# A change to a kernel

A Trainium2 kernel in raw Bass. Each change is traced through the code before it is run; then its result is given, and at the end why.

## The inputs

The reference program's inputs, by name, type and shape:

~~~text
x: float32 [32, 64, 512]
ctx_4096: float32 [32, 64, 512]
mask_BxSxS2_ff0: float32 [32, 64, 64]
g_xattn: float32 [1]
g_ffn: float32 [1]
L0_xattn_wq: float32 [512, 4096]
L0_xattn_wk: float32 [512, 1024]
L0_xattn_wv: float32 [512, 1024]
L0_xattn_wo: float32 [4096, 512]
L0_ffn_route_w: float32 [8, 512]
L0_ffn_A: float32 [8, 16, 512]
L0_ffn_Bw: float32 [8, 512, 16]
~~~

## The kernel

This version passes the check below. Parts that the changes do not touch are left out, as marked.

~~~python
from contextlib import ExitStack
import numpy as np
import concourse.bass as bass
from concourse import mybir
from concourse.alu_op_type import AluOpType as ALU
F32 = mybir.dt.float32
F32R = mybir.dt.float32r
ACT = mybir.ActivationFunctionType
AX = mybir.AxisListType
P = 128
BATCH, SEQ, DM = 32, 64, 512
HEADS, KV_HEADS, DH = 32, 8, 128
# ... lines 13 to 15 left out
KT = DM // P
GROUP = HEADS // KV_HEADS
HALVES, CHUNKS, SUBS = 2, 2, 2
ALL_CHUNKS = HALVES * CHUNKS
CHUNK = BATCH * SEQ // ALL_CHUNKS
CHUNK_TILES = CHUNK // P
HALF_TILES = CHUNKS * CHUNK_TILES
TILES = HALVES * HALF_TILES
CHUNK_SEQS = CHUNK // SEQ
SUB_SEQS = CHUNK_SEQS // SUBS
PAIRS = SUB_SEQS // 2
HEAD_PAIRS = GROUP // 2
ER = EXPERTS * RANK
ROUTED = EXPERTS + ER
GROUPS = HALVES * KV_HEADS
UNITS = GROUPS * CHUNKS
STEPS = UNITS * SUBS
HALF_STEPS = STEPS // 2
WIDE = STEPS - 4
ROWS = HEAD_PAIRS * SUB_SEQS
# ... lines 36 to 42 stand in the diff
COS, SIN, IDENT, RANKS = 0, SEQ, 2 * SEQ, 2 * SEQ + P
TABLE = RANKS + EXPERTS
V_PARTS = [(ch, tt) for ch in range(2) for tt in range(CHUNK_TILES)]
def keys_of(i):
    return [("k", i, h) for h in range(KV_HEADS)]
def values_of(i):
    return [("v", i, part) for part in range(len(V_PARTS))]
JOBS = [*keys_of(0), *values_of(0), *keys_of(1), *values_of(1), *values_of(2), *values_of(3), *keys_of(3), *keys_of(2)]
JOB_NO = {job: n for n, job in enumerate(JOBS)}
K_NO = {job: n for n, job in enumerate(j for j in JOBS if j[0] == "k")}
V_NO = {job: n for n, job in enumerate(j for j in JOBS if j[0] == "v")}
K_JOBS = len(K_NO)
VALUES_MADE = JOB_NO[values_of(3)[-1]] + 1
KEYS_3_MADE = JOB_NO[keys_of(3)[-1]] + 1
FIRST = [("wk", 0)] + [("ctx", 0, kt) for kt in range(KT)] + [("wk", 1)]
BEFORE_JOBS = len(FIRST)
SPLITS_BESIDE = {n: [("wk", n + 2)] for n in range(KV_HEADS - 2)}
for _kt in range(KT):
    SPLITS_BESIDE.setdefault(3 + _kt, []).append(("wv", _kt, 0))
    SPLITS_BESIDE.setdefault(7 + _kt, []).append(("wv", _kt, 1))
# ... lines 63 to 69 stand in the diff
FETCH_BESIDE = {}
for _n in sorted(SPLITS_BESIDE):
    for _w in SPLITS_BESIDE[_n]:
        if _w in FIRST[AT_ONCE:]:
            FETCH_BESIDE.setdefault(max(_n - 4, 0) if _n < 20 else _n - 8, []).append(_w)
X_PAIRS = [[("x", half, tt, c) for c in range(CHUNKS)] for half in range(HALVES) for tt in range(CHUNK_TILES)]
X_BESIDE = {8: 4, 11: 5, 13: 6, 16: 7, 32: 0, 35: 1, 38: 2, 41: 3}
X_COMBINE, X_TURN, X_PLACES = 1, 4, 3
X_ORDER = list(X_BESIDE.values())
X_NO = {pair: n for n, pair in enumerate(X_ORDER)}
X_FETCH = [6, 8, 9] + [n + X_TURN + 1 for n in list(X_BESIDE)[:-X_PLACES]]
RING = [("wo", n) for n in range(HEADS)]
RING_NO = {w: n for n, w in enumerate(RING)}
FIRST_NO = {w: n for n, w in enumerate(FIRST)}
SPLIT_NO = {w: n for n, w in enumerate(w for w in FIRST + RING)}
def low_on_vector(w):
    if w[0] == "wo":
        return w[1] < GROUP or w[1] % GROUP == 3
    return w[0] in ("ctx", "wk") or (w[0] == "wv" and w[2] == 1 and w[1] >= 2)
LOW_NO = {}
for _v in (True, False):
    LOW_NO.update({w: n for n, w in enumerate(w for w in FIRST + RING if low_on_vector(w) == _v)})
# ... lines 92 to 94 left out
PIECE_OF = {A: i for i, (first, n) in enumerate(PIECES) for A in range(first, first + n)}
# ... lines 96 to 114 left out
def sums_of(k):
    early, middle, late = products_of(k)
    done = [i for b, i in early]
    after = [i for b, i in late]
    b = (early or [(0, 0)])[0][0]
    return ([(b, j) for j, s in enumerate(SUMS) if s[1] in done], [(b, j) for j, s in enumerate(SUMS) if s[1] in after])
def ropes_of(k):
    early, late = sums_of(k)
    pending = sums_of(k - 1)[1] if k else [(1, 3)]
    pending = [q for q in pending if q[1] == 3]
    rest = [q for q in late if q[1] != 3]
    if len(early) == 2:
        return early[:1], early[1:], rest
    return pending, early, rest
Q_AFTER = {50: [(0, 0), (0, 1)], 51: [(0, 2)], 52: [(0, 3)], 53: [(0, 4), (0, 5)], 55: [(0, 6)],
# ... lines 130 to 135 stand in the diff
_blocks = []
for _G in range(GROUPS):
    for _hp in range(HEAD_PAIRS):
        if _G and _hp == 1:
            _free += [(Q_SLOT[_G - 1, h, 0], (_G - 1, 0)) for h in range(HEAD_PAIRS)]
        for _c in range(CHUNKS):
            _s, _user = _free.pop(0)
# ... lines 143 to 147 left out
for _n, _job in enumerate(JOBS):
# ... lines 149 to 153 left out
ROPE_NO = {rope: n for n, rope in enumerate(ROPES)}
# ... lines 155 to 157 left out
for _e in range(0, HALF_TILES, 2):
    _k = 30 + _e // 2
    place(_k, 3, "turn", _e)
    place(_k, 3, "turn", _e + 1)
    place(_k, 4, "route", _e)
    place(_k, 4, "route", _e + 1)
    place(_k, 6, "turn weighted", _e)
    place(_k, 6, "turn weighted", _e + 1)
# ... lines 166 to 172 left out
NORMS = [x for n in sorted(X_BESIDE) for x in X_PAIRS[X_BESIDE[n]]]
NORMS += [("expert", t) for t in range(TILES)]
NORM_NO = {norm: n for n, norm in enumerate(NORMS)}
def wo_late(k):
    G, r = divmod(k, 4)
    lot = [[GROUP * G + 2, GROUP * G + 3] if G else [], [GROUP * G + 4], [GROUP * G + 5], []][r]
    return [n for n in lot if n < HEADS] if G < KV_HEADS else []
def build(nc, x, ctx_T, mask, g_attn, g_ffn, wq, wk, wv, wo, routed_w, lora_b, table, out):
# ... lines 181 to 185 left out
    v_kept = nc.dram_tensor("v_kept", (ALL_CHUNKS, KV_HEADS, 2, P, CHUNK_TILES, DH), F32, kind="Internal").ap()
    wq_kept = nc.dram_tensor("wq_kept", (HEAD_PAIRS_ALL, P, BLOCKS, 2, 2, DH), F32, kind="Internal").ap()
    xB_kept = nc.dram_tensor("xB_kept", (BLOCKS, P, 2, 2, CHUNK), F32, kind="Internal").ap()
    wo_kept = nc.dram_tensor("wo_kept", (HEADS, P, 2, DM), F32, kind="Internal").ap()
    with ExitStack() as stack:
        def bank(name):
            return stack.enter_context(nc.psum_tensor(name, [P, 512], F32))
        def sem(name):
            return stack.enter_context(nc.semaphore(name))
        def sb_at(offset, name, shape, dt=F32):
            return nc.alloc_sbuf_tensor_at(name, shape, dt, offset=offset)
        xB = sb_at(2048, "xB", [P, BLOCKS, 2, 2, CHUNK], F32R)
        near_raw = sb_at(2048, "near_raw", [P, NEAR, 512])
        base = 2048 + 57344
        wv_s = sb_at(base, "wv_s", [P, 2, KT, KV_HEADS * DH], F32R)
        ctxT = [sb_at(base + 32768 + 16384 * i, f"ctxT{i}", [P, 2, KT, CHUNK], F32R) for i in range(2)]
        wk_s = sb_at(base + 65536, "wk_s", [P, KV_HEADS, 2, KT, DH], F32R)
        vst = sb_at(base + 98304, "vst", [P, VST, 2, 512], F32R)
        kst = sb_at(base + 114688, "kst", [P, KST, CHUNK])
        wq_s = sb_at(base, "wq_s", [P, 2, BLOCKS, 2, 2, DH], F32R)
        k_r = sb_at(base + 28672, "k_r", [P, 2, CHUNK])
        acc = sb_at(base + 32768, "acc", [P, HALF_TILES, DM])
        wo_s = [sb_at(base + place, f"wo_s{i}", [P, 2, DM], F32R)
                for i, place in enumerate((49152, 53248, 57344, 61440, 86016, 114688))]
# ... lines 210 to 231 stand in the diff
        tab = sb("tab", [P, TABLE])
        routedT = sb("routedT", [P, KT, ROUTED])
        lora_bT = sb("lora_bT", [P, DM])
        gates = sb("gates", [P, 2])
        gates_t = sb("gates_t", [P, 2])
        stats = sb("stats", [P, 4, 6])
        moments = sb("moments", [P, 4, 2])
        var_eps = sb("var_eps", [P, 4])
        rstd = sb("rstd", [P, 4])
        power = sb("power", [P, 1])
        neg_max = sb("neg_max", [P, 2, ROWS])
        row_sum = sb("row_sum", [P, 2, ROWS])
        row_inv = sb("row_inv", [P, 2, ROWS])
        top = sb("top", [P, 2, 2 + 2 * EXPERTS])
        assert cursor[0] <= 229344
        proj = [bank(f"proj{i}") for i in range(3)]
        small, score, turned = bank("small"), bank("score"), bank("turned")
        attn = [bank("attn0"), bank("attn1")]
        kv_banks = [score, turned] + attn
        table_in, gates_in, routed_in = sem("table_in"), sem("gates_in"), sem("routed_in")
        mask_in = [sem(f"mask_in{c}") for c in range(CHUNKS)]
        acc_in = [sem(f"acc_in{t}") for t in range(HALF_TILES)]
        x_in = [sem(f"x_in{i}") for i in range(X_PLACES)]
        first_in = [sem(f"first_in{i}") for i in range(len(FIRST))]
        xB_moved = [sem(f"xB_moved{i}") for i in range(BLOCKS)]
        raw_in = [sem(f"raw_in{i}") for i in range(RAW)]
        wq_raw_in = [sem(f"wq_raw_in{i}") for i in range(2)]
        wq_in = [sem(f"wq_in{i}") for i in range(2)]
        wo_in = [sem(f"wo_in{i}") for i in range(WO_SLOTS)]
        k_in = [sem(f"k_in{i}") for i in range(2)]
        v_in = [sem(f"v_in{i}") for i in range(2)]
        k_stored = [sem(f"k_stored{i}") for i in range(KST)]
        v_stored = [sem(f"v_stored{i}") for i in range(VST)]
        wq_stored = [sem(f"wq_stored{i}") for i in range(2)]
        wo_stored = [sem(f"wo_stored{i}") for i in range(WO_SLOTS)]
        stored = [sem(f"stored{t}") for t in range(HALF_TILES)]
        made, x_turned, produced, scored = sem("made"), sem("x_turned"), sem("produced"), sem("scored")
        probs_turned, values_used, out_projected = sem("probs_turned"), sem("values_used"), sem("out_projected")
        x1_turned, routed, weighted_turned, mixed = sem("x1_turned"), sem("routed"), sem("weighted_turned"), sem("mixed")
        gates_ready, x_high, raw_high, wq_high = sem("gates_ready"), sem("x_high"), sem("raw_high"), sem("wq_high")
        shifted, exponentials, probs_high, v_high = sem("shifted"), sem("exponentials"), sem("probs_high"), sem("v_high")
        copied, out_high = sem("copied"), sem("out_high")
        x1_copied, weighted_copied = sem("x1_copied"), sem("weighted_copied")
        raw_low_v, x_low, q_summed = sem("raw_low_v"), sem("x_low"), sem("q_summed")
        ln_stats, ln_moments, ln_var, ln_done = sem("ln_stats"), sem("ln_moments"), sem("ln_var"), sem("ln_done")
        times_cos, rope_added, masked, max_found = sem("times_cos"), sem("rope_added"), sem("masked"), sem("max_found")
        summed, inverted, probs_low, v_low = sem("summed"), sem("inverted"), sem("probs_low"), sem("v_low")
# ... lines 279 to 284 stand in the diff
        ident = tab[:, IDENT:IDENT + P]
        def raw_place(w):
            if w in RING_NO:
                return raw[:, RING_NO[w] % RAW, :]
            n = FIRST_NO[w]
# ... lines 290 to 296 stand in the diff
            if w[0] == "x":
                return x_in[x_number(w) % X_PLACES], 16 * CHUNKS * (x_number(w) // X_PLACES + 1)
            if w in FIRST_NO:
                return first_in[FIRST_NO[w]], 16
            return raw_in[RING_NO[w] % RAW], 16 * (RING_NO[w] // RAW + 1)
        def lows_made(w):
            return (raw_low_v if low_on_vector(w) else raw_low_g), LOW_NO[w] + 1
        def raw_source(w):
# ... lines 305 to 310 left out
            if w[0] == "wo":
                return wo[w[1] * DH:(w[1] + 1) * DH, :]
            return x_tiles[w[1] * HALF_TILES + w[3] * CHUNK_TILES + w[2]]
        def raw_halves(w):
# ... lines 315 to 317 left out
            if w[0] == "wk":
                return *(wk_s[:, w[1], part] for part in range(2)), here.rearrange("p (k n) -> p k n", k=KT)
            if w[0] == "wv":
                return *(wv_s[:, part, w[1], w[2] * 512:(w[2] + 1) * 512] for part in range(2)), here
            return wo_s[w[1] % WO_SLOTS][:, 0], wo_s[w[1] % WO_SLOTS][:, 1], here
        def wq_halves(b, piece):
            first, blocks = PIECES[piece]
            here = wq_s[:, b % 2, first:first + blocks]
            if piece == 0:
                src = wq_raw[:, b % 2, :, 0:DH].rearrange("p (b k) n -> p b k n", b=2)
            elif piece == 1:
                src = wq_raw[:, b % 2, 2:4, DH:2 * DH].unsqueeze(1)
            else:
                src = combined[:, first - S2:first - S2 + 2]
            return here[:, :, 0], here[:, :, 1], src
# ... lines 333 to 338 left out
        def expert_place(t):
            return late_s[:, t % 2, :] if t >= HALF_TILES and t % 4 >= 2 else expert_s[:, t % 2, :]
        def expert_banks(t):
            if t >= HALF_TILES:
                work = (score, turned) if t >= TILES - 2 else (small, proj[2])
                return proj[t % 2], work[t % 2]
            return (turned, score)[t % 2], (small, score)[t % 2]
        def by_seq(ap):
            return ap.rearrange("p (b s) -> p b s", s=SEQ)
        def rotated(r):
            return rot[:, r % 2, :]
        def chunk_of(u):
            G, c = divmod(u, CHUNKS)
            return G, c, (G // KV_HEADS) * CHUNKS + c
        def x_split(pair):
            tt = pair % CHUNK_TILES
            cols = slice(tt * P, (tt + 1) * P)
            for i, b in enumerate(proj):
                yield b[:, :].rearrange("p (b k t) -> p b k t", b=2, k=2), [
                    xB[:, 2 * i:2 * i + 2, part, :, cols] for part in range(2)]
            yield small[:, 0:2 * P].rearrange("p (b k t) -> p b k t", b=1, k=2), [
                xB[:, 6:7, part, :, cols] for part in range(2)]
        block = stack.enter_context(nc.Block())
        @block.sync
        def _(e):
            def fetch_raw(n):
                w = RING[n]
                if n >= RAW:
                    e.wait_ge(*lows_made(RING[n - RAW]))
                else:
                    e.wait_ge(x_turned, 4 * len(X_PAIRS))
                e.dma_start(raw_place(w), raw_source(w)).then_inc(raw_in[n % RAW], 16)
            def fetch_x(no):
                if no >= X_PLACES:
                    e.wait_ge(x_turned, 4 * (no - X_PLACES) + 4)
                for w in X_PAIRS[X_ORDER[no]]:
                    e.dma_start(x_place(w), raw_source(w)).then_inc(x_in[no % X_PLACES], 16)
# ... lines 376 to 384 left out
            def store_job(job):
# ... lines 386 to 390 left out
                else:
# ... lines 392 to 394 left out
                    for part in range(2):
                        e.dma_start(v_kept[i, 4 * ch:4 * ch + 4, part, :, tt, :].rearrange("g r d -> r g d"),
                                    vst[:, n % VST, part, :].rearrange("p (g d) -> p g d", g=4).bitcast(F32)).then_inc(
                                        v_stored[n % VST], 16)
            def fetch_mask(index):
                c = index % CHUNKS
                if index >= CHUNKS:
                    e.wait_ge(masked, 4 * (KV_HEADS - 1) + 2 * c + 2)
                e.dma_start(mask_sb[:, c], mask[index]).then_inc(mask_in[c], 16)
# ... lines 404 to 412 left out
            def fetch_keys(u):
                G, c, index = chunk_of(u)
                g = G % KV_HEADS
                if u >= 2:
                    e.wait_ge(scored, SUBS * (u - 1))
                if G < KV_HEADS:
                    n = K_NO["k", index, g]
                    e.wait_ge(k_stored[n % KST], 16 * (n // KST + 1))
                elif g == 0:
                    for slot in range(KST):
                        e.wait_ge(k_stored[slot], 16 * K_JOBS // KST)
                e.dma_start(k_r[:, u % 2, :], k_kept[g, index]).then_inc(k_in[u % 2], 16)
            def fetch_values(u):
# ... lines 426 to 432 stand in the diff
                for twin in range(2):
                    for part in range(2):
# ... lines 435 to 440 stand in the diff
            def fetch_wo(n):
                G, h = divmod(n - WO_SLOTS, GROUP)
                e.wait_ge(out_projected, GROUP * (2 * (4 * G + 3) + 1) + h + 1)
                m = n % HEADS
                e.wait_ge(wo_stored[m % WO_SLOTS], 16 * (m // WO_SLOTS + 1))
                if n - WO_SLOTS < HEADS:
# ... lines 447 to 455 left out
            def fetch_first(w):
                e.dma_start(raw_place(w).rearrange("p (k n) -> p k n", k=KT) if w[0] == "wk" else raw_place(w),
                            raw_source(w)).then_inc(first_in[FIRST_NO[w]], 16)
            def store_xB(B):
                e.wait_ge(x_low, 4 * CHUNK_TILES)
                e.dma_start(xB_kept[B].rearrange("p h k n -> p (h k n)"),
                            xB[:, B].rearrange("p h k n -> p (h k n)").bitcast(F32)).then_inc(xB_moved[B], 16)
            def fetch_xB(i):
                B = PRODUCTS[i][1]
                e.wait_ge(produced, BLOCKS * (HEAD_PAIRS_ALL - 1) + i + 1)
                e.wait_ge(xB_moved[B], 16)
                e.dma_start(xB[:, B].rearrange("p h k n -> p (h k n)").bitcast(F32),
                            xB_kept[B].rearrange("p h k n -> p (h k n)")).then_inc(xB_moved[B], 16)
            for w in FIRST[:BEFORE_JOBS]:
                fetch_first(w)
# ... lines 471 to 477 stand in the diff
                        fetch_x(no)
                if n == 48:
                    for i in range(RAW):
                        fetch_raw(i)
                for w in FETCH_BESIDE.get(n, ()):
                    fetch_first(w)
                if n == 12:
                    for c in range(CHUNKS):
                        fetch_mask(c)
                    for i, g in enumerate((g_attn, g_ffn)):
# ... lines 488 to 496 left out
                if n == 40:
                    e.wait_ge(*lows_made(("ctx", 3, KT - 1)))
                    fetch_wq_raw(0)
                    fetch_wq_raw(1)
                if n in (54, 58):
                    fetch_wq_raw(2 + (n - 54) // 4)
                if n in (51, 55):
                    store_wq((n - 51) // 4)
                if n == 50:
# ... lines 506 to 511 stand in the diff
                    fetch_values(1)
            for n in range(KT):
                store_wo(n)
            e.wait_ge(made, len(JOBS))
            for t in range(HALF_TILES):
                fetch_acc(0, t)
            store_job(JOBS[-1])
            store_wq(2)
            for k in range(STEPS + 1):
                for n in wo_late(k - 1) if k else ():
                    store_wo(n)
                done = KT + sum(len(wo_late(j)) for j in range(k))
                while ring < min(len(RING), RAW + done):
                    fetch_raw(ring)
                    ring += 1
# ... lines 527 to 540 left out
                if k % 4 == 0:
                    G = k // 4
                    for n in range(max(GROUP * G + 2, HEADS), min(GROUP * G + 6, GROUP * GROUPS)):
                        fetch_wo(n)
                if k in (30, 32):
                    fetch_mask(CHUNKS + (k - 30) // 2)
# ... lines 547 to 554 left out
        def _(e):
# ... lines 556 to 559 left out
            def turn(b, at, src, rows=P, cols=1):
                for i in range(cols):
                    last = e.transpose(b[:, at + i * rows:at + (i + 1) * rows], src[:, i * P:(i + 1) * P], ident[0:rows, 0:rows])
                return last
            def make(n):
# ... lines 565 to 573 left out
                if n:
                    e.wait_ge(*lows_made(("ctx", i, KT - 1)))
                if kind == "k":
                    e.wait_ge(*lows_made(("wk", which)))
                for kt in range(KT):
# ... lines 579 to 583 left out
                    for m, (s, mv) in enumerate(SPLIT_PRODUCTS):
# ... lines 585 to 588 left out
                        last = e.matmul(b[:, :], stationary, moving, start=(kt == 0 and m == 0), stop=(kt == KT - 1 and m == 2))
                last.then_inc(made, 1)
            def turn_x(pair):
                c0, c1 = (x_place(w) for w in X_PAIRS[pair])
                T = combined[:, :, :, :].rearrange("p b k n -> p (b k n)")
                e.wait_ge(ln_done, NORM_NO[X_PAIRS[pair][1]] + 1)
                for i in range(4):
# ... lines 596 to 598 left out
                    if i == 0:
                        last = turn(b, 0, c0, cols=4)
                    elif i < 3:
                        e.wait_ge(x_combined, 4 * X_NO[pair] + 4)
                        last = turn(b, 0, T[:, (i - 1) * 512:i * 512], cols=4)
                    else:
                        last = turn(b, 0, c1[:, 256:512], cols=2)
                    last.then_inc(x_turned, 1)
            def product(b, i):
                A, B, where = PRODUCTS[i]
                if i == 0:
                    e.wait_ge(x_low, 4 * len(X_PAIRS))
# ... lines 611 to 632 left out
                for kt in range(2):
                    for m, (s, mv) in enumerate(SPLIT_PRODUCTS):
                        last = e.matmul(dst[:, :], wq_s[:, b % 2, A, s, kt, :], xB[:, B, mv, kt, :],
                                        start=(first and kt == 0 and m == 0), stop=(kt == 1 and m == 2), skip_group_check=True)
                last.then_inc(produced, 1)
            def scores(k):
                u, s = divmod(k, SUBS)
                G, c, index = chunk_of(u)
# ... lines 641 to 645 left out
                for hp in range(HEAD_PAIRS):
                    for b in range(SUB_SEQS):
                        seq = s * SUB_SEQS + b
                        col = (hp * SUB_SEQS + b) * SEQ
                        two_heads = q_r[Q_SLOT[G, hp, c]][:, seq, :, :].rearrange("p h s -> p (h s)")
                        last = e.matmul(score[:, col:col + SEQ], two_heads, k_r[:, u % 2, seq * SEQ:(seq + 1) * SEQ],
                                        start=True, stop=True)
                last.then_inc(scored, 1)
            def turn_probs(k):
                e.wait_ge(normalised, k + 1)
                free(turned)
                for bp in range(PAIRS):
                    for hp in range(HEAD_PAIRS):
                        src = (hp * PAIRS + bp) * P
                        dst = (bp * HEAD_PAIRS + hp) * P
                        last = e.transpose(turned[:, dst:dst + P], prob_of(k)[:, src:src + P], ident)
                last.then_inc(probs_turned, 1)
                drained[turned.name] = probs_low, 2 * k + 2
# ... lines 664 to 688 stand in the diff
                        e.wait_ge(*lows_made(("wo", n)))
                    else:
                        e.wait_ge(wo_in[n % WO_SLOTS], 16 * len([m for m in range(HEADS, n + 1) if (m - n) % WO_SLOTS == 0]))
                    for i, (s, m) in enumerate(SPLIT_PRODUCTS):
                        last = e.matmul(attn[bp][:, :], o_s[:, s, bp, h, :], wo_s[n % WO_SLOTS][:, m, :],
                                        start=(h == 0 and i == 0), stop=(h == GROUP - 1 and i == 2))
                    last.then_inc(out_projected, 1)
            def expert(what, t):
                at, par = expert_place(t), t % 2
                b_turn, b_work = expert_banks(t)
                if what == "turn":
# ... lines 700 to 708 left out
                    turn(b_turn, 0, at, cols=KT).then_inc(x1_turned, 1)
                    drained[b_turn.name] = x1_copied, t + 1
                elif what == "route":
# ... lines 712 to 721 left out
                    for i in range(KT):
                        last = e.matmul(b_work[:, 0:ROUTED], at[:, i * P:(i + 1) * P], routedT[:, i, :],
                                        start=(i == 0), stop=(i == KT - 1))
                    last.then_inc(routed, 1)
                elif what == "turn weighted":
                    e.wait_ge(weighted, t + 1)
                    turn(b_work, 0, at[:, 0:ER]).then_inc(weighted_turned, 1)
# ... lines 729 to 753 left out
            drained[turned.name] = times_cos, ROPE_NO[JOBS[-3]] + 1
            drained["attn"] = times_cos, ROPE_NO[JOBS[-1]] + 1
            for k in range(WIDE):
                first, middle, last = products_of(k)
# ... lines 758 to 779 left out
                for b, i in last[:1]:
                    product(b, i)
                between(k, 7)
                for b, i in last[1:]:
# ... lines 784 to 802 left out
            experts("turn", k)
# ... lines 804 to 808 left out
            experts("turn weighted", k)
            project_out(k + 2, 1)
            experts("turn", k + 1)
# ... lines 812 to 815 left out
            experts("turn weighted", k + 1)
            project_out(k + 3, 1)
            experts("turn", k + 2)
            experts("mix", k + 1)
            experts("route", k + 2)
            experts("turn", k + 3)
            experts("turn weighted", k + 2)
            experts("route", k + 3)
            experts("mix", k + 2)
            experts("turn weighted", k + 3)
            experts("mix", k + 3)
        @block.vector
        def _(e):
            def norm_begin(norm, src):
# ... lines 830 to 833 left out
                e.bn_stats(stats[:, i, :], src).then_inc(ln_stats, 1)
# ... lines 835 to 838 left out
            def norm_end(norm, dst, src):
# ... lines 840 to 842 left out
                e.tensor_scalar(dst, src, moments[:, i, 0:1], rstd[:, i:i + 1], ALU.subtract, ALU.mult).then_inc(ln_done, 1)
            def x_norms_begin(pair):
                for w in X_PAIRS[pair]:
                    e.wait_ge(*raw_here(w))
                    norm_begin(w, x_place(w))
            def x_norms_end(pair):
                for w in X_PAIRS[pair]:
                    norm_end(w, x_place(w), x_place(w))
            def x_lows(pair):
                for i, (src, (high, low)) in enumerate(x_split(pair)):
                    e.wait_ge(x_high, 4 * X_NO[pair] + i + 1)
                    e.tensor_tensor(low, src, high.bitcast(F32), ALU.subtract).then_inc(x_low, 1)
            def raw_low(w):
                if low_on_vector(w):
                    high, low, here = raw_halves(w)
                    e.wait_ge(raw_high, SPLIT_NO[w] + 1)
                    e.tensor_tensor(low, here, high.bitcast(F32), ALU.subtract).then_inc(raw_low_v, 1)
            def by_cos(r, dst, src):
                cos = tab[:, COS:COS + SEQ].unsqueeze(1).to_broadcast([P, CHUNK_SEQS, SEQ])
                e.wait_ge(shifted, r + 1)
                e.tensor_tensor(dst, src, cos, ALU.mult).then_inc(times_cos, 1)
# ... lines 864 to 867 left out
            def finish_job(n):
# ... lines 869 to 876 left out
                else:
                    v = V_NO[job]
                    high, low = (vst[:, v % VST, part, :] for part in range(2))
                    e.wait_ge(v_high, v + 1)
                    e.tensor_tensor(low, b[:, :], high.bitcast(F32), ALU.subtract).then_inc(v_low, 1)
# ... lines 882 to 907 left out
            def mask_scores(k):
                u, s = divmod(k, SUBS)
                G, c, index = chunk_of(u)
                m = mask_sb[:, c, s * SUB_SEQS:(s + 1) * SUB_SEQS, :].rearrange("p b k -> p (b k)").unsqueeze(1).to_broadcast(
                    [P, HEAD_PAIRS, SUB_SEQS * SEQ])
                e.wait_ge(scored, k + 1)
                e.wait_ge(mask_in[c], 16 * (index // CHUNKS + 1))
# ... lines 915 to 921 left out
            def sum_rows(k):
                e.wait_ge(exponentials, k + 1)
                e.tensor_reduce(row_sum[:, k % 2, :], by_row(k), AX.X, ALU.add).then_inc(summed, 1)
                e.wait_ge(summed, k + 1)
                e.reciprocal(row_inv[:, k % 2, :], row_sum[:, k % 2, :]).then_inc(inverted, 1)
            def prob_low(k):
# ... lines 928 to 940 stand in the diff
                G, c, index = chunk_of(u)
                tile = c * CHUNK_TILES + sub * PAIRS + bp
                e.wait_ge(out_projected, GROUP * (2 * k + bp + 1))
                if k < 4:
                    e.wait_ge(gates_ready, 1)
                e.wait_ge(acc_in[tile], 16 * (G // KV_HEADS + 1))
                if G % KV_HEADS:
                    e.wait_ge(x1_added, 2 * (k - CHUNKS * SUBS) + bp + 1)
                e.scalar_tensor_tensor(out=acc[:, tile, :], in0=attn[bp][:, :], scalar=gates_t[:, 0:1], in1=acc[:, tile, :],
                                       op0=ALU.mult, op1=ALU.add).then_inc(x1_added, 1)
            def expert_norms_begin(tiles):
                for t in tiles:
                    last = HALF_STEPS - 4 + HALF_STEPS * (t // HALF_TILES) + t % HALF_TILES // 2
                    e.wait_ge(x1_added, 2 * last + t % 2 + 1)
                    norm_begin(("expert", t), acc[:, t % HALF_TILES, :])
            def expert_norms_end(tiles):
                for t in tiles:
# ... lines 958 to 991 left out
            for w in FIRST[:BEFORE_JOBS] + SPLITS_BESIDE[0]:
                raw_low(w)
            for n in range(len(JOBS)):
# ... lines 995 to 1006 left out
                for w in SPLITS_BESIDE.get(n + 1, ()) if n + 1 < KEYS_3_MADE else ():
                    raw_low(w)
                finish_key(JOBS[n])
                for w in SPLITS_BESIDE.get(n, ()) if n >= KEYS_3_MADE else ():
# ... lines 1011 to 1020 left out
            for k in range(WIDE):
                early, late = sums_of(k)
                ropes = ropes_of(k)
                if k:
                    mask_scores(k)
                    attn_low(k - 1, 0)
                    attn_low(k - 1, 1)
                    for n in wo_late(k - 1):
                        raw_low(("wo", n))
# ... lines 1030 to 1063 left out
            attn_low(k - 1, 0)
            attn_low(k - 1, 1)
# ... lines 1066 to 1074 left out
            attn_low(k, 0)
            attn_low(k, 1)
# ... lines 1077 to 1082 left out
            attn_low(k + 1, 0)
            attn_low(k + 1, 1)
# ... lines 1085 to 1091 left out
            attn_low(k + 2, 0)
            attn_low(k + 2, 1)
# ... lines 1094 to 1099 left out
            attn_low(k + 3, 0)
            attn_low(k + 3, 1)
# ... lines 1102 to 1104 left out
            for bp in range(PAIRS):
                add_out(k + 3, bp)
                expert_norms_begin(tiles_of(k + 3)[bp:bp + 1])
# ... lines 1108 to 1114 left out
        def _(e):
            def x_highs(pair):
                for i, (src, (high, low)) in enumerate(x_split(pair)):
                    e.wait_ge(x_turned, 4 * X_NO[pair] + i + 1)
# ... lines 1119 to 1121 left out
                    elif X_NO[pair] == CHUNK_TILES:
                        for B in range(BLOCKS)[2 * i:2 * i + 2]:
                            e.wait_ge(xB_moved[B], 16)
                    e.activation(high, src, ACT.Copy).then_inc(x_high, 1)
            def raw_split(w):
                high, low, here = raw_halves(w)
# ... lines 1128 to 1130 left out
                if w[0] == "wo":
                    n = w[1]
                    if n < GROUP:
# ... lines 1134 to 1139 left out
                    else:
                        G, h = divmod(n - WO_SLOTS, GROUP)
                        e.wait_ge(out_projected, GROUP * (2 * (4 * G + 3) + 1) + h + 1)
                        e.wait_ge(wo_stored[n % WO_SLOTS], 16 * (n // WO_SLOTS))
                e.activation(high, here, ACT.Copy).then_inc(raw_high, 1)
            def wq_split(b, piece):
                high, low, src = wq_halves(b, piece)
# ... lines 1147 to 1154 left out
                e.activation(high, src, ACT.Copy).then_inc(wq_high, 1)
            def shift(r, src):
                half = DH // 2
# ... lines 1158 to 1160 left out
                e.activation(dst[0:half], src[half:DH], ACT.Copy)
                e.activation(dst[half:DH], src[0:half], ACT.Copy).then_inc(shifted, 1)
            def finish_job(n):
# ... lines 1164 to 1169 left out
                else:
# ... lines 1171 to 1173 left out
                    e.activation(vst[:, v % VST, 0, :], b[:, :], ACT.Copy).then_inc(v_high, 1)
            def copy_product(b, i):
                if i in COPIED_AFTER:
# ... lines 1177 to 1180 left out
                    e.activation(copies[:, copy, :], proj[PRODUCTS[i][2]][:, :], ACT.Copy).then_inc(copied, 1)
            def q_shift(b, j):
                e.wait_ge(q_summed, 4 * b + j + 1)
                shift(ROPE_NO["q", b, j], q_tile(b, j))
            def exponential(k):
                e.wait_ge(less_max, k + 1)
                e.activation(prob_of(k)[:, :], prob_of(k)[:, :], ACT.Exp).then_inc(exponentials, 1)
# ... lines 1188 to 1204 stand in the diff
                if what == "turn":
                    e.wait_ge(x1_turned, t + 1)
                    e.activation(at, b_turn[:, :], ACT.Copy).then_inc(x1_copied, 1)
                elif what == "turn weighted":
                    e.wait_ge(weighted_turned, t + 1)
                    e.activation(at[:, ER:ER + P], b_work[:, 0:P], ACT.Copy).then_inc(weighted_copied, 1)
            def between(k, at):
# ... lines 1212 to 1215 left out
            for n in range(len(JOBS)):
                for w in SPLITS_BESIDE.get(n, ()):
# ... lines 1218 to 1235 left out
            for k in range(WIDE):
                first, middle, last = products_of(k)
                ropes = ropes_of(k)
                between(k, 0)
                if k:
                    attn_high(k - 1, 0)
                    attn_high(k - 1, 1)
# ... lines 1243 to 1262 left out
                for p in last:
# ... lines 1264 to 1267 left out
                for n in wo_late(k):
                    raw_split(("wo", n))
# ... lines 1270 to 1274 left out
            attn_high(k - 1, 0)
            attn_high(k - 1, 1)
# ... lines 1277 to 1280 left out
            attn_high(k, 0)
            attn_high(k, 1)
            prob_high(k + 1)
            exponential(k + 2)
            attn_high(k + 1, 0)
            attn_high(k + 1, 1)
            prob_high(k + 2)
            exponential(k + 3)
            experts("turn", k)
            attn_high(k + 2, 0)
            attn_high(k + 2, 1)
            prob_high(k + 3)
            experts("turn weighted", k)
            experts("turn", k + 1)
            attn_high(k + 3, 0)
            attn_high(k + 3, 1)
            experts("turn weighted", k + 1)
            experts("turn", k + 2)
            experts("turn", k + 3)
            experts("turn weighted", k + 2)
            experts("turn weighted", k + 3)
        @block.gpsimd
        def _(e):
# ... lines 1304 to 1311 left out
            def raw_low(w):
                if not low_on_vector(w):
                    high, low, here = raw_halves(w)
                    e.wait_ge(raw_high, SPLIT_NO[w] + 1)
                    e.tensor_tensor(low, here, high.bitcast(F32), ALU.subtract).then_inc(raw_low_g, 1)
            def combine_weights(b):
                a11, a12 = wq_raw[:, b % 2, 0:2, 0:DH], wq_raw[:, b % 2, 2:4, 0:DH]
                a21, a22 = wq_raw[:, b % 2, 0:2, DH:2 * DH], wq_raw[:, b % 2, 2:4, DH:2 * DH]
# ... lines 1320 to 1323 left out
                else:
                    e.wait_ge(x_turned, 4 * len(X_PAIRS))
# ... lines 1326 to 1331 left out
            def weight_low(b, piece):
                high, low, src = wq_halves(b, piece)
                e.wait_ge(wq_high, 4 * b + piece + 1)
                e.tensor_tensor(low, src, high.bitcast(F32), ALU.subtract).then_inc(wq_low, 1)
            def combine_x(pair):
                c0, c1 = (x_place(w) for w in X_PAIRS[pair])
# ... lines 1338 to 1340 left out
                e.wait_ge(ln_done, NORM_NO[X_PAIRS[pair][1]] + 1)
                if no:
                    e.wait_ge(x_turned, 4 * no - 1)
# ... lines 1344 to 1349 left out
            def x_norms(pair):
                for w in X_PAIRS[pair]:
                    inverse_std(w)
            def by_sin(r):
                r3 = by_seq(rotated(r))
                sin = tab[:, SIN:SIN + SEQ].unsqueeze(1).to_broadcast([P, CHUNK_SEQS, SEQ])
# ... lines 1356 to 1359 left out
            def subtract_max(k):
                e.wait_ge(max_found, k + 1)
                e.tensor_tensor(by_row(k), by_row(k), neg_max[:, k % 2, :].unsqueeze(2).to_broadcast([P, ROWS, SEQ]),
                                ALU.add).then_inc(less_max, 1)
            def normalise(k):
                e.wait_ge(inverted, k + 1)
                e.tensor_tensor(by_row(k), by_row(k), row_inv[:, k % 2, :].unsqueeze(2).to_broadcast([P, ROWS, SEQ]),
# ... lines 1367 to 1370 left out
            for n in range(len(JOBS)):
# ... lines 1372 to 1374 left out
                for w in SPLITS_BESIDE.get(n, ()) if early else ():
                    raw_low(w)
                if n - X_COMBINE in X_BESIDE:
                    combine_x(X_BESIDE[n - X_COMBINE])
                if n in X_BESIDE:
                    x_norms(X_BESIDE[n])
                if JOBS[n][0] == "k":
                    by_sin(ROPE_NO[JOBS[n]])
                if n in ROPE_BESIDE:
# ... lines 1384 to 1389 stand in the diff
                    raw_low(w)
            normalise(0)
            for k in range(WIDE):
                ropes = ropes_of(k)
                pieces = weights_of(k)
                if k:
# ... lines 1396 to 1419 left out
                for n in wo_late(k):
                    raw_low(("wo", n))
# ... lines 1422 to 1437 left out
            for last in range(k + 1, STEPS):
                expert_norms(last)
def constants():
    half = DH // 2
    inv_freq = np.float32(1.0) / np.float32(ROPE_BASE) ** (np.arange(0, DH, 2, dtype=np.float32) / np.float32(DH))
    angle = np.arange(SEQ, dtype=np.float32)[None, :] * inv_freq.astype(np.float32)[:, None]
    table = np.zeros((P, TABLE), np.float32)
    table[:, COS:COS + SEQ] = np.concatenate([np.cos(angle), np.cos(angle)])
    table[:, SIN:SIN + SEQ] = np.concatenate([-np.sin(angle), np.sin(angle)])
# ... lines 1447 to 1449 left out
def kernel(**inputs):
# ... lines 1451 to 1453 left out
    laid = {
        "in_x": given["x"],
        "in_ctx_T": given["ctx_4096"].reshape(BATCH * SEQ, DM).T,
        "in_mask": np.tile(given["mask_BxSxS2_ff0"].reshape(ALL_CHUNKS, CHUNK_SEQS, SEQ, SEQ).transpose(0, 2, 1, 3), (1, 2, 1, 1)),
        "in_g_xattn": given["g_xattn"],
        "in_g_ffn": given["g_ffn"],
        "in_wq": given["L0_xattn_wq"].reshape(KT, P, HEAD_PAIRS_ALL, 2 * DH).transpose(2, 1, 0, 3),
        "in_wk": given["L0_xattn_wk"].reshape(KT, P, KV_HEADS, DH).transpose(2, 1, 0, 3),
        "in_wv": given["L0_xattn_wv"],
        "in_wo": given["L0_xattn_wo"],
        "in_routed_w": np.concatenate([given["L0_ffn_route_w"], given["L0_ffn_A"].reshape(ER, DM)]).T.reshape(
            KT, P, ROUTED).transpose(1, 0, 2),
        "in_lora_b": given["L0_ffn_Bw"].transpose(0, 2, 1).reshape(ER, DM),
# ... lines 1467 to 1473 left out
    args.append(nc.dram_tensor("out", (BATCH, SEQ, DM), F32, kind="ExternalOutput").ap())
# ... lines 1475 to 1477 left out
~~~

## The check

Each version is built for the chip and then run in the instruction-level simulator with its race detector on. The run must end, and the outputs must be finite and agree with the reference within bounds. A version can fail by a data race, a semaphore race, a deadlock, NaN or inf, wrong values, a read of memory that it has not written, or a refusal by the build. The simulator fills memory that was never written with NaN and refuses most reads of bytes that still belong to an earlier tile.

## Change 1, to the kernel above

~~~diff
--- before.py
+++ after.py
@@ -36,7 +36,7 @@
 SCALE = float(np.float32(1) / np.sqrt(np.float32(DH)))
 SPLIT_PRODUCTS = ((0, 0), (0, 1), (1, 0))
 TWIN_ROWS = (slice(0, SEQ), slice(SEQ, 2 * SEQ))
-RAW = 4
+RAW = 2
 WO_SLOTS = GROUP + 2
 Q_SLOTS = 6
 VST, KST = 4, 4
@@ -63,7 +63,7 @@
     SPLITS_BESIDE.setdefault(8 + _kt, []).append(("ctx", 1, _kt))
     SPLITS_BESIDE[22 + _kt] = [("ctx", 2, _kt)]
     SPLITS_BESIDE[33 + _kt] = [("ctx", 3, _kt)]
-    SPLITS_BESIDE[57 + _kt] = [("wo", _kt)]
+    SPLITS_BESIDE[(57, 58, 60, 62)[_kt]] = [("wo", _kt)]
 FIRST += [w for n in sorted(SPLITS_BESIDE) for w in SPLITS_BESIDE[n] if w[0] != "wo"]
 NEAR = len(FIRST) - 2 * KT
 AT_ONCE = BEFORE_JOBS + 3
@@ -130,6 +130,7 @@
            56: [(1, 0), (1, 1)], 57: [(1, 2)], 58: [(1, 3)], 59: [(1, 4), (1, 5)], 61: [(1, 6)]}
 SUMS_BESIDE = {51: [(0, 0)], 54: [(0, 1), (0, 2)], 56: [(0, 3)], 57: [(1, 0)], 60: [(1, 1), (1, 2)], 62: [(1, 3)]}
 SCORES_AFTER = 62
+ZEROS_BESIDE = 54
 ROPE_BESIDE = {51: (0, 0), 54: (0, 1), 55: (0, 2), 56: (0, 3), 57: (1, 0), 60: (1, 1), 61: (1, 2)}
 Q_SLOT, Q_BEFORE = {}, {}
 _free = [(s, None) for s in range(Q_SLOTS)]
@@ -210,22 +211,25 @@
         v_s = sb_at(base + 65536, "v_s", [P, 2, 2, CHUNK_TILES, DH], F32R)
         p_high = sb_at(base + 73728, "p_high", [P, 2, 512], F32R)
         o_s = sb_at(base + 77824, "o_s", [P, 2, PAIRS, GROUP, P], F32R)
-        p_low = sb_at(base + 90112, "p_low", [P, 512], F32R)
         q_r = [sb_at(base + place, f"q_r{i}", [P, CHUNK_SEQS, 2, SEQ])
                for i, place in enumerate((98304, 102400, 106496, 110592, 94208, 118784))]
         wq_raw = sb_at(base + 122880, "wq_raw", [P, 2, KT, 2 * DH])
-        expert_s = sb_at(base + 131072, "expert_s", [P, 2, DM])
+        x_third = sb_at(base + 131072, "x_third", [P, 2, DM])
+        p_low = sb_at(base + 131072, "p_low", [P, PAIRS, 2, GROUP * SEQ], F32R)
         copies = sb_at(base + 135168, "copies", [P, 3, CHUNK])
         prob_even = sb_at(base + 141312, "prob_even", [P, 512])
         prob_odd = sb_at(base + 92160, "prob_odd", [P, 512])
         late_s = sb_at(base + 122880, "late_s", [P, 2, DM])
+        expert_s = sb_at(base + 126976, "expert_s", [P, 2, DM])
         far_raw = [sb_at(base + place, f"far_raw{i}", [P, KT, 512]) for i, place in enumerate((135168, 122880))]
         cursor = [base + 143360]
         def sb(name, shape, dt=F32):
             offset = cursor[0]
             cursor[0] += (4 * int(np.prod(shape[1:])) + 31) // 32 * 32
             return sb_at(offset, name, shape, dt)
+        x_near = sb_at(cursor[0], "x_near", [P, 2 * CHUNKS, 512])
         raw = sb("raw", [P, RAW, 512])
+        v_both = sb("v_both", [P, 2, CHUNK_TILES, DH], F32R)
         combined = sb("combined", [P, 4, 2, P])
         rot = sb("rot", [P, 2, CHUNK])
         mask_sb = sb("mask_sb", [P, CHUNKS, CHUNK_SEQS, SEQ])
@@ -279,6 +283,7 @@
         out_low, x1_added = sem("out_low"), sem("x1_added")
         top_found, top_ranked, rank_found, weight_set = sem("top_found"), sem("top_ranked"), sem("rank_found"), sem("weight_set")
         weighted, out_ready = sem("weighted"), sem("out_ready")
+        zeros_set = sem("zeros_set")
         power_set, ln_rstd, times_sin, less_max = sem("power_set"), sem("ln_rstd"), sem("times_sin"), sem("less_max")
         normalised, raw_low_g, wq_low = sem("normalised"), sem("raw_low_g"), sem("wq_low")
         wq_combined, x_combined = sem("wq_combined"), sem("x_combined")
@@ -290,7 +295,7 @@
             return near_raw[:, n, :] if n < NEAR else far_raw[(n - NEAR) // KT][:, (n - NEAR) % KT, :]
         def x_place(w):
             turn = x_number(w) % X_PLACES
-            return expert_s[:, w[3], :] if turn == X_PLACES - 1 else raw[:, CHUNKS * turn + w[3], :]
+            return x_third[:, w[3], :] if turn == X_PLACES - 1 else x_near[:, CHUNKS * turn + w[3], :]
         def x_number(w):
             return X_NO[X_PAIRS.index([w[:3] + (c,) for c in range(CHUNKS)])]
         def raw_here(w):
@@ -426,7 +431,9 @@
                 G, c, index = chunk_of(u)
                 g = G % KV_HEADS
                 if u >= 2:
-                    e.wait_ge(values_used, SUBS * (u - 1))
+                    e.wait_ge(values_used, PAIRS * SUBS * (u - 1))
+                else:
+                    e.wait_ge(x_turned, 4 * len(X_PAIRS))
                 if u == 0 or u == 1 or G == KV_HEADS:
                     for slot in range(VST):
                         e.wait_ge(v_stored[slot], 32 * len(range(slot, len(V_NO), VST)))
@@ -435,6 +442,7 @@
                         rows = TWIN_ROWS[twin if part == 0 else 1 - twin]
                         e.dma_start(v_s[rows, u % 2, twin, :, :].bitcast(F32),
                                     v_kept[index, g, part, TWIN_ROWS[twin]]).then_inc(v_in[u % 2], 16)
+                e.dma_start(v_both[:, u % 2, :, :].bitcast(F32), v_kept[index, g, 0]).then_inc(v_in[u % 2], 16)
             def store_wo(n):
                 e.wait_ge(*lows_made(("wo", n)))
                 e.dma_start(wo_kept[n], wo_s[n % WO_SLOTS][:, :, :].bitcast(F32)).then_inc(wo_stored[n % WO_SLOTS], 16)
@@ -471,7 +479,7 @@
             e.dma_start(tab[:, :], table).then_inc(table_in, 16)
             for w in FIRST[BEFORE_JOBS:AT_ONCE]:
                 fetch_first(w)
-            ring = RAW
+            ring = KT
             for n, job in enumerate(JOBS):
                 for no in range(len(X_PAIRS)):
                     if X_FETCH[no] == n:
@@ -506,6 +514,8 @@
                     e.wait_ge(made, VALUES_MADE)
                     fetch_keys(0)
                     fetch_keys(1)
+                if n in (59, 61):
+                    fetch_raw(RAW + (n - 59) // 2)
                 if n == 60:
                     e.wait_ge(made, KEYS_3_MADE + 2)
                     fetch_values(0)
@@ -664,25 +674,22 @@
             def times_values(k):
                 u, s = divmod(k, SUBS)
                 tiles = [s * PAIRS + bp for bp in range(PAIRS)]
-                e.wait_ge(v_in[u % 2], 64 * (u // 2 + 1))
+                e.wait_ge(v_in[u % 2], 80 * (u // 2 + 1))
                 e.wait_ge(probs_low, 2 * k + 2)
                 if k == 0:
                     e.wait_ge(*drained["attn"])
                 cols = [slice(bp * GROUP * SEQ, (bp + 1) * GROUP * SEQ) for bp in range(PAIRS)]
-                for twin in range(2):
+                for bp in range(PAIRS):
                     if k:
-                        e.wait_ge(x1_added, 2 * k - 1 + twin)
-                    for bp in range(PAIRS):
-                        e.matmul(attn[twin][:, cols[bp]], v_s[:, u % 2, twin, tiles[bp], :], p_high[:, twin, cols[bp]],
-                                 start=(bp == 0), stop=False, skip_group_check=True)
-                for bp in range(PAIRS):
-                    for twin, rows in enumerate(TWIN_ROWS):
-                        last = e.matmul(attn[twin][:, cols[bp]], v_s[rows, u % 2, twin, tiles[bp], :], p_low[rows, cols[bp]],
-                                        start=False, stop=True, skip_group_check=True)
-                last.then_inc(values_used, 1)
+                        e.wait_ge(x1_added, 2 * k - 1 + bp)
+                    for twin in range(2):
+                        e.matmul(attn[bp][:, cols[twin]], v_s[:, u % 2, twin, tiles[bp], :], p_high[:, twin, cols[bp]],
+                                 start=(twin == 0), stop=False, skip_group_check=True)
+                    e.matmul(attn[bp][:, :], v_both[:, u % 2, tiles[bp], :], p_low[:, bp].rearrange("p t n -> p (t n)"),
+                             start=False, stop=True, skip_group_check=True).then_inc(values_used, 1)
             def project_out(k, bp):
                 G = k // (CHUNKS * SUBS)
-                e.wait_ge(out_low, 2 * k + 2)
+                e.wait_ge(out_low, 2 * k + bp + 1)
                 for h in range(GROUP):
                     n = G * GROUP + h
                     if n < HEADS:
@@ -928,13 +935,16 @@
                 for twin, rows in enumerate(TWIN_ROWS):
                     e.wait_ge(probs_high, 2 * k + twin + 1)
                     if k:
-                        e.wait_ge(values_used, k)
-                    e.tensor_tensor(p_low[rows, :], turned[rows, :], p_high[rows, twin, :].bitcast(F32),
+                        e.wait_ge(values_used, PAIRS * k)
+                    else:
+                        e.wait_ge(zeros_set, 1)
+                    e.tensor_tensor(p_low[rows, :, twin, :], turned[rows, :].rearrange("p (b n) -> p b n", b=PAIRS),
+                                    p_high[rows, twin, :].bitcast(F32).rearrange("p (b n) -> p b n", b=PAIRS),
                                     ALU.subtract).then_inc(probs_low, 1)
-            def attn_low(k, twin):
-                src = attn[twin][:, :].rearrange("p (b h q) -> p b h q", b=PAIRS, h=GROUP)
-                high, low = (o_s[:, part, :, :, SEQ * twin:SEQ * twin + SEQ] for part in (0, 1))
-                e.wait_ge(out_high, 2 * k + twin + 1)
+            def attn_low(k, bp):
+                src = attn[bp][:, :].rearrange("p (t h q) -> p h t q", t=2, h=GROUP)
+                high, low = (o_s[:, part, bp, :, :].rearrange("p h (t q) -> p h t q", t=2) for part in (0, 1))
+                e.wait_ge(out_high, 2 * k + bp + 1)
                 e.tensor_tensor(low, src, high.bitcast(F32), ALU.subtract).then_inc(out_low, 1)
             def add_out(k, bp):
                 u, sub = divmod(k, SUBS)
@@ -1188,17 +1198,17 @@
             def prob_high(k):
                 e.wait_ge(probs_turned, k + 1)
                 if k:
-                    e.wait_ge(values_used, k)
+                    e.wait_ge(values_used, PAIRS * k)
                 for twin, rows in enumerate(TWIN_ROWS):
                     e.activation(p_high[TWIN_ROWS[1 - twin], twin, :], turned[rows, :], ACT.Copy)
                     e.activation(p_high[rows, twin, :], turned[rows, :], ACT.Copy).then_inc(probs_high, 1)
-            def attn_high(k, twin):
-                if twin == 0:
-                    e.wait_ge(values_used, k + 1)
-                    if k:
-                        e.wait_ge(out_projected, GROUP * 2 * k)
-                src = attn[twin][:, :].rearrange("p (b h q) -> p b h q", b=PAIRS, h=GROUP)
-                e.activation(o_s[:, 0, :, :, SEQ * twin:SEQ * twin + SEQ], src, ACT.Copy).then_inc(out_high, 1)
+            def attn_high(k, bp):
+                e.wait_ge(values_used, PAIRS * k + bp + 1)
+                if k:
+                    e.wait_ge(out_projected, GROUP * (2 * k - 1 + bp))
+                src = attn[bp][:, :].rearrange("p (t h q) -> p h t q", t=2, h=GROUP)
+                high = o_s[:, 0, bp, :, :].rearrange("p h (t q) -> p h t q", t=2)
+                e.activation(high, src, ACT.Copy).then_inc(out_high, 1)
             def expert(what, t):
                 at = expert_place(t)
                 b_turn, b_work = expert_banks(t)
@@ -1384,6 +1394,9 @@
                     by_sin(ROPE_NO["q", *ROPE_BESIDE[n]])
                 if n in COMBINED_BESIDE:
                     combine_weights(COMBINED_BESIDE[n])
+                if n == ZEROS_BESIDE:
+                    e.wait_ge(x_turned, 4 * len(X_PAIRS))
+                    e.memset(p_low[:, :, :, :].bitcast(F32), 0.0).then_inc(zeros_set, 1)
                 for w in WQ_BESIDE.get(n, ()):
                     weight_low(*w)
                 for w in SPLITS_BESIDE.get(n, ()) if not early else ():
~~~

### Trace

1. The diff in order.
 - `RAW` goes from 4 to 2: `raw` slots and `raw_in` semaphores.
 - wo splits 0..3 move to jobs 57, 58, 60, 62.
 - `ZEROS_BESIDE = 54` and semaphore `zeros_set` are new.
 - `p_low` becomes [P,2,2,256] at base+131072. `x_third` takes that place for x, and `expert_s` moves to base+126976.
 - `x_near` is placed at the cursor; `v_both` is new.
 - `fetch_values` has new waits and a fifth DMA.
 - `ring = KT`, with `fetch_raw` at n 59 and 61.
 - `times_values` and `project_out` go by bp instead of twin.
 - `prob_low`, `attn_low` and `attn_high` get new views and counts, and `prob_high` a new count.
 - GpSimd gets a memset of `p_low`.

2. Space. `x_near = sb_at(cursor[0], ...)` does not advance the cursor. It is 2\*2\*2048 = 8192 bytes. `raw` now takes 4096 and `v_both` takes 2\*4\*128\*4 = 4096, which equals the old `raw` of 8192. The later cursor positions are therefore unchanged, and the assert sees the same total.

3. `x_near` lies over `raw` and `v_both`; can x still be live there? `fetch_raw(0)` and `fetch_raw(1)` wait `x_turned >= 32`; `fetch_raw(2)` waits lows of wo0 on the same queue, later. `fetch_values(0)` and `(1)` wait `x_turned, 4 * len(X_PAIRS)` = 32. TensorE reaches 32 only after `ln_done` and `x_combined` waits of the last pair, so Vector and GpSimd accesses precede it. Closed by these `x_turned` waits.

4. Ring with two slots. At n=48, wo0 and wo1 are fetched. At n=59, `fetch_raw(2)` waits `lows_made(RING[0])`, made by Vector at job 57. At n=61, `fetch_raw(3)` waits wo1, made at job 58. ScalarE uses wo2 at job 60 and wo3 at job 62. Could SP wait for work that needs its own later fetch? At n=59 it needs job 57's low, which rests on raw fetched at 48; at n=61 it needs job 58's. Each precedes the job that consumes the new slot, so there is no cycle in the printed lines. The start condition for n < GROUP in `raw_split` is left out.

5. Ring in the steps. k=0: done=4, so ring 4 and 5 are fetched, waiting on wo2 and wo3, both already passed in `store_wo`. k=2: done=5, ring 6. k=3: done=6, ring 7. k=5: `wo_late(4)` = [6, 7], done=8, ring 8 and 9; `wo_late(5)` = [8] is split at that step. `ring < RAW + done` makes `RING[ring - RAW]` one whose low was already awaited by `store_wo`. Near the end `min(len(RING), ...)` stops at 32. `raw_in[n % 2]` has one DMA in flight, with value 16\*(n//2+1). No deadlock found.

6. `p_low` at 131072..135168 from base: 2\*2\*256\*4 = 4096 bytes, the bytes of `x_third`. `copies` starts at 135168, `wq_raw` ends at 131072, and `far_raw[0]` starts at 135168. The memset waits `x_turned` 32, after the last x use. Every byte is written by it; `prob_low(0)` waits `zeros_set, 1`, and later steps follow on Vector, where each also waits `values_used, PAIRS * k`. Only the diagonal blocks are rewritten, so the zeros remain. TensorE waits `probs_low` and thereby the memset too. A GpSimd memset of SBUF is a permitted operation; zeros carry no rounding question in value.

7. `expert_s` at 126976..131072 is the bytes of `wq_raw[:, 1]`. Can head pair 15 (slot 1) still be read? Expert tile 0 needs `x1_added` of step 28 (`HALF_STEPS - 4`). Step 28 is G=7, whose scores use both head pairs, 14 and 15. Queries from 15 need products, which need `wq_low`, posted after GpSimd and ScalarE read `wq_raw`. Later halves use `wq_kept`, stored from `wq_s`. The exact step of each weight piece is in left-out lines, but the dependency chain through scores supports order. `late_s` at 122880..126976 ends where `expert_s` begins.

8. `v_in`: 4 old DMAs plus one, 5\*16 = 80 per unit, matching `80 * (u // 2 + 1)`. `values_used` now rises by 2 per step. For u=2, `PAIRS * SUBS * 1` = 4, i.e. steps 0 and 1, unit 0 done; for u=31 it is 120, steps 0..59, units 0..29. Both `v_s` and `v_both` slots are free then. `prob_high` waits 2k, all earlier steps. No stale count in the printed users.

9. Arithmetic of `times_values`. `turned` rows are (twin, key) and columns (bp, head, q). Bank `attn[bp]` gets columns twin\*256..: the high products by `v_s[:, u % 2, twin, ...]`, whose rows hold high in the twin's own half and low in the other. Then one matmul of `v_both` (part 0, high, 128 rows) with `p_low[:, bp]`, 512 columns, block-diagonal: rows of twin 0 contribute only to t=0. This gives high\*low as before. Flags: start on twin 0 clears the bank's bits and overwrites; twin 1 finds clear bits and overwrites; the last adds over all 512. This follows the Trainium skill's PSUM page on `first_mm` clearing a whole bank. 512 fp32 fits one bank.

10. Output views. `"p (t h q) -> p h t q"` reads the bank as written; `o_s[:, part, bp]` with (t q) inside 128 is what `project_out` reads as `o_s[:, s, bp, h, :]`. Three free dimensions, as in the old view; `attn_low` has one PSUM input.

11. Bank and `o_s` order. `attn_high(k, bp)` waits values_used 2k+bp+1 and out_projected 4\*(2k-1+bp): for k=1, bp=0 that is 4, projection (0,0); for k=63, bp=1 it is 508, projection (62,1). `project_out` waits out_low 2k+bp+1, so both readers of `attn[bp]` are finished before TensorE writes it. `times_values` waits x1_added 2k-1+bp, the add of (k-1, bp), before reopening the bank. While one bank is projected the other may be read, which the PSUM page allows as a different bank. No collision.

12. Weighing. No printed line gives a fault. The riskiest new accesses are `expert_s` over `wq_raw[:, 1]`, closed by the score chain to `x1_added`, and the zero blocks of `p_low`, closed by `e.wait_ge(zeros_set, 1)`. What remains is unseen lines using `values_used` or the moved buffers, and builder rules on the memset of an F32R tensor. The forecast is that the version passes.

Verdict before the run: it passes the check (chance of passing: 83 in 100).

### Result

The version passed the check. It also gave the right result on a Trainium2 chip.

## Why change 1 passed

A near version deadlocked:

~~~text
DeadlockException: Deadlock detected!
simulate(): machine quiescent with 18 timeline(s) still parked — deadlock:
  core 0 I-12599: parked on SemWait { wait: SyncWait { sync_type: semaphore, id: 155, ant_name: Some("raw_in0"), wait_mode: sem_ge_imm, wait_value: Some(32), wait_reg: None }, receive_overhead_ns: 4 }
  core 0 I-14936: parked on SemWait { wait: SyncWait { sync_type: semaphore, id: 210, ant_name: Some("shifted"), wait_mode: sem_ge_imm, wait_value: Some(33), wait_reg: None }, receive_overhead_ns: 35 }
[cut]
~~~

From that version to this one:

~~~diff
--- before.py
+++ after.py
@@ -64,5 +64,5 @@
     SPLITS_BESIDE[22 + _kt] = [("ctx", 2, _kt)]
     SPLITS_BESIDE[33 + _kt] = [("ctx", 3, _kt)]
-    SPLITS_BESIDE[57 + _kt] = [("wo", _kt)]
+    SPLITS_BESIDE[(57, 58, 60, 62)[_kt]] = [("wo", _kt)]
 FIRST += [w for n in sorted(SPLITS_BESIDE) for w in SPLITS_BESIDE[n] if w[0] != "wo"]
 NEAR = len(FIRST) - 2 * KT
@@ -480,5 +480,5 @@
             for w in FIRST[BEFORE_JOBS:AT_ONCE]:
                 fetch_first(w)
-            ring = RAW
+            ring = KT
             for n, job in enumerate(JOBS):
                 for no in range(len(X_PAIRS)):
@@ -515,4 +515,6 @@
                     fetch_keys(0)
                     fetch_keys(1)
+                if n in (59, 61):
+                    fetch_raw(RAW + (n - 59) // 2)
                 if n == 60:
                     e.wait_ge(made, KEYS_3_MADE + 2)
~~~

The weak place is the raw ring after `RAW` drops to 2. SP fetches wo0 and wo1 at `n == 48`. After the job loop it runs `store_wo(n)` for 0 to 3, each waiting for `lows_made`, and only then enters the steps loop that advances `ring`. Chunks wo2 and wo3 must therefore each be fetched ahead of their own `store_wo`.

`if n in (59, 61):` with `fetch_raw(RAW + (n - 59) // 2)` does that. Slot 0 is refilled once wo0's low is made (job 57) and slot 1 once wo1's is (job 58). The splits of wo2 and wo3 move to jobs 60 and 62, and `ring = KT` stops a second fetch.

The near version lacked these lines. Its `raw_in0` wait for 32 is wo2's count, 16 * (2 // 2 + 1); the only earlier fetch into that slot, wo0's, gives 16. The parked instruction is likely ScalarE's split of wo2. SP cannot reach the ring loop, since `store_wo(2)` needs that split, though it may park earlier. The `shifted` wait for 33 is likely a follower.

Before the change, `RAW = 4` let all four chunks be fetched at `n == 48`. The rule, from the code: a wait must not precede, on its own queue, the fetch it depends on. Whether moving the splits alone matters was not run.

The trace in hindsight. The forecast was right. Step 4 decided it: it asked whether SP waits for work that needs its own later fetch, and closed that with the fetches at 59 and 61. Step 5 carries the ring on correctly from `ring = KT`. Neither says that `store_wo` before the steps loop is one of the waits that make the two fetches necessary.

Step 11 is false in one number: "for k=63, bp=1 it is 508". The value is 4 * (126 - 1 + 1) = 504, which is indeed projection (62,1). Step 1 misreads the diff in two small places: wo0 and wo1 keep jobs 57 and 58, and `project_out` already went by bp, with only its wait changed.

Step 7 rested on left-out lines for the product waits and `wq_kept`, and step 4 on the left-out start condition in `raw_split`. The pass settles for the build the doubt about the memset of an F32R tensor.

To carry over. When a ring of slots shrinks, list each chunk consumed before the loop that refills the ring, and check that its fetch stands on the issuing queue ahead of every wait that depends on that chunk.
